# A change to a kernel

A Trainium2 kernel in raw Bass. Each change is traced through the code before it is run; then its result is given, and at the end why.

## The inputs

From the reference program:

~~~python
kernel_name = 'mk_dlrm_tower_d1_rec_r8_6a60c3'
~~~

The reference program's inputs, by name, type and shape:

~~~text
dense_ctx: float32 [512, 16]
ids: int32 [512, 39]
tbl_0: float32 [125000, 16]
tbl_1: float32 [1000, 16]
tbl_2: float32 [1000, 16]
tbl_3: float32 [1250, 16]
tbl_4: float32 [1250, 16]
tbl_5: float32 [1000, 16]
tbl_6: float32 [125000, 16]
tbl_7: float32 [125000, 16]
tbl_8: float32 [1250, 16]
tbl_9: float32 [1250, 16]
tbl_10: float32 [12500, 16]
tbl_11: float32 [1000, 16]
tbl_12: float32 [12500, 16]
tbl_13: float32 [125000, 16]
tbl_14: float32 [1250, 16]
tbl_15: float32 [1250, 16]
tbl_16: float32 [1000, 16]
tbl_17: float32 [1250, 16]
tbl_18: float32 [125000, 16]
tbl_19: float32 [1000, 16]
tbl_20: float32 [1000, 16]
tbl_21: float32 [1000, 16]
tbl_22: float32 [12500, 16]
tbl_23: float32 [1250, 16]
tbl_24: float32 [1250, 16]
tbl_25: float32 [1250, 16]
tbl_26: float32 [125000, 16]
tbl_27: float32 [1250, 16]
tbl_28: float32 [1000, 16]
tbl_29: float32 [125000, 16]
tbl_30: float32 [125000, 16]
tbl_31: float32 [12500, 16]
tbl_32: float32 [12500, 16]
tbl_33: float32 [1250, 16]
tbl_34: float32 [125000, 16]
tbl_35: float32 [1250, 16]
tbl_36: float32 [1000, 16]
tbl_37: float32 [1000, 16]
tbl_38: float32 [12500, 16]
W_top1: float32 [400, 512]
b_top1: float32 [512]
W_top2: float32 [512, 256]
b_top2: float32 [256]
W_top3: float32 [256, 1]
L0_rec_f0: float32 [1521, 128]
L0_rec_f1: float32 [4992, 128]
L0_rec_f2: float32 [4992, 128]
~~~

## The kernel

This version passes the check below.

~~~python
import numpy as np
import concourse.bass as bass
from concourse import mybir
from contextlib import ExitStack
B, F, D, M = 512, 39, 16, 128
P = 128
BLOCKS = B // P
TB = P // D
CHUNKS = 4
TILES = 4
CPOS = TILES * P
CB = TILES * TB
SH = 3
NT = 7
NSHIFT = (F + 1) // 2
FR = F + 1
PR = SH * FR
XR = SH * (NT - 1) + PR
NR = 4
STORES = -(-XR // F)
BPOS = P * D
FG = 4
NG = 10
ZF = TB * F
ZC = ZF + TB
PAD = 2 * TB
H1, H2 = 512, 256
DC = 16
def fields(g):
    return range(FG * g, min(FG * (g + 1), F))
ACT_GROUPS = [0, 2, 4, 5, 7, 9]
DVE_GROUPS = [1, 3, 6, 8]
NA, ND = len(ACT_GROUPS), len(DVE_GROUPS)
DVE_FIELDS = sum(len(fields(g)) for g in DVE_GROUPS)
POOL_GROUPS = 4
FOLDS = POOL_GROUPS
YA = 3
SUMS = 5
SLOTS = TILES * NG
Z_G = 3
ZOUT_G = 4
SUM_G = {1: 0, 3: 1, 4: 2, 6: 3, 8: 4, 9: 5}
T_SLOT = {(2, 30): 0, (2, 32): 1, (2, 35): 2, (2, 37): 3}
X0T_SLOT = 8
PROD_SLOT = {9 + 5 * t // 2: t for t in range(NT)}
L0_SLOT = {14 + 5 * t // 2: t for t in range(NT)}
X1_SLOT = 31
EARLY = 16
def slots_back(k, n, back):
    return divmod(k * SLOTS + n - back, SLOTS)
def program(nc, ids, tables, w0a, w0b, w1, w2, wt1, bt1, wt2, bt2, wt3, ctx_t, ident_d, mask_d, x0d, out):
    f32 = mybir.dt.float32
    f32r = mybir.dt.float32r
    i32 = mybir.dt.int32
    ALU = mybir.AluOpType
    ACT = mybir.ActivationFunctionType
    AX = mybir.AxisListType
    stack = ExitStack()
    with stack:
        def sb(name, shape, dt=f32):
            return stack.enter_context(nc.sbuf_tensor(name, shape, dt))
        def pb(name):
            return stack.enter_context(nc.psum_tensor(name, [P, 512], f32))
        def sem(name):
            return stack.enter_context(nc.semaphore(name))
        w1h = sb("w1h", [P, F, M], f32r)
        w1l = sb("w1l", [P, F, M], f32r)
        w2s = sb("w2s", [P, F, M])
        z_all = sb("z_all", [P, F, PAD + B])
        w1raw = z_all[:, :, :].rearrange("p f b -> p (f b)")[:, 0:F * M]
        w0braw = z_all[0:PR, :, :].rearrange("p f b -> p (f b)")[:, F * M:F * M + NT * M]
        w0s = sb("w0s", [PR, NT, M])
        x1h = sb("x1h", [P, 2, CPOS], f32r)
        x1l = sb("x1l", [P, 2, CPOS], f32r)
        xs = sb("xs", [F, P, D])
        ident = sb("ident", [P, P])
        mask = sb("mask", [P, TB])
        bdiag = sb("bdiag", [P, TILES, ZC])
        x0t = sb("x0t", [P, 2, TILES, F + 1])
        cur1 = sb("cur1", [P, TILES, M])
        acc = sb("acc", [P, 2, 2, M])
        fold = sb("fold", [P, 2, FG * M])
        out0 = sb("out0", [P, B])
        out1 = sb("out1", [P, PAD + B])
        idx = sb("idx", [P, F], i32)
        b1c = sb("b1c", [P, H1 // P])
        b2c = sb("b2c", [P, H2 // P])
        w3c = sb("w3c", [P, H2 // P])
        ctx_sb = sb("ctx_sb", [DC, B])
        yrow = sb("yrow", [1, B])
        arena = sb("arena", [P, 6256])
        prod = arena[:, 0:3072].rearrange("p (s f m) -> p s f m", s=NA, f=FG)
        rep = arena[0:PR, 3072:3584]
        z = arena[0:PR, 3584:5632].rearrange("p (s n) -> p s n", s=NR)
        emb = arena[:, 5632:5632 + F * D].rearrange("p (f d) -> p f d", d=D)
        wt1_sb = arena[:, 3072:5120].rearrange("p (k n) -> p k n", k=4)
        wt2_sb = arena[:, 2048:3072].rearrange("p (k n) -> p k n", k=4)
        h1 = arena[:, 0:2048].rearrange("p (k n) -> p k n", k=4)
        out2 = arena[:, 5632:6144]
        h2 = fold
        ya = [pb(f"ya{i}") for i in range(YA)]
        yd = [pb("yd0"), pb("yd1")]
        c0 = pb("c0")
        misc = [pb("misc0"), pb("misc1")]
        first_banks = [ya[0], yd[0], ya[1], yd[1]]
        mlp_banks = [*ya, c0]
        idx_in = sem("idx_in")
        const_in = sem("const_in")
        w1_in = sem("w1_in")
        late_in = sem("late_in")
        wt1_in = sem("wt1_in")
        wt2_in = sem("wt2_in")
        emb_in = sem("emb_in")
        out_done = sem("out_done")
        startup = sem("startup")
        w0_ready = sem("w0_ready")
        w1h_ready = sem("w1h_ready")
        w1l_ready = sem("w1l_ready")
        emb_used = sem("emb_used")
        t_start = sem("t_start")
        gather_start = sem("gather_start")
        misc_full = sem("misc_full")
        misc_free = sem("misc_free")
        xs_ready = sem("xs_ready")
        x0t_ready = sem("x0t_ready")
        x0d_done = sem("x0d_done")
        rep_in = sem("rep_in")
        roll_in = [sem(f"roll_in{i}") for i in range(NR)]
        z_ready = sem("z_ready")
        l0_done = sem("l0_done")
        x1_hi = sem("x1_hi")
        x1_ready = sem("x1_ready")
        ya_full = sem("ya_full")
        yd_full = sem("yd_full")
        prod_ready = sem("prod_ready")
        acc_step = sem("acc_step")
        fold_step = sem("fold_step")
        bdiag_ready = sem("bdiag_ready")
        sum_step = sem("sum_step")
        cur1_ready = sem("cur1_ready")
        z_in = sem("z_in")
        o2_full = sem("o2_full")
        o2_ready = sem("o2_ready")
        h1_full = sem("h1_full")
        h1_ready = sem("h1_ready")
        h2_full = sem("h2_full")
        h2_ready = sem("h2_ready")
        y_full = sem("y_full")
        y_ready = sem("y_ready")
        block = stack.enter_context(nc.Block())
        def uses(last):
            order = []
            for k in range(CHUNKS):
                for n in range(SLOTS):
                    if n % NG == Z_G:
                        order.append(("z", k, n // NG))
                    if (k, n) in T_SLOT and not last:
                        order.append(("t", T_SLOT[k, n]))
                    if n == X0T_SLOT and not (last and k == CHUNKS - 1):
                        order.append(("x0t", k))
            return {what: n for n, what in enumerate(order)}
        USES = {False: uses(False), True: uses(True)}
        assert len(USES[False]) % 2 == 0
        def misc_use(bt, last, *what):
            n = 5 + USES[last][what]
            return bt * len(USES[False]) + n, misc[n % 2]
        LAST_USE = len(USES[False]) * (BLOCKS - 1) + 5 + len(USES[True])
        def rolled(k, t):
            return (k * NT + t) % NR, (k * NT + t) // NR
        @block.sync
        def _(sp):
            sp.dma_start(idx[:], ids[0:P, :]).then_inc(idx_in, 16)
            sp.dma_start(ident[:], ident_d).then_inc(const_in, 16)
            sp.dma_start(mask[:], mask_d).then_inc(const_in, 16)
            sp.dma_start(w0s[:].rearrange("p t m -> p (t m)"), w0a).then_inc(const_in, 16)
            sp.dma_start(w0braw, w0b).then_inc(const_in, 16)
            sp.dma_start(w1raw.rearrange("p (f m) -> p f m", m=M), w1.rearrange("(f g) m -> g f m", g=M)).then_inc(w1_in, 16)
            sp.dma_start(w2s[:], w2.rearrange("(f g) m -> g f m", g=M)).then_inc(late_in, 16)
            sp.dma_start(b1c[:], bt1).then_inc(late_in, 16)
            sp.dma_start(b2c[:], bt2).then_inc(late_in, 16)
            sp.dma_start(w3c[:], wt3).then_inc(late_in, 16)
            sp.dma_start(ctx_sb[:], ctx_t).then_inc(late_in, 16)
            def store_x0(bt, first, n):
                if first == 0:
                    sp.wait_ge(xs_ready, bt * 4 + 4)
                for row in range(0, XR, F):
                    rows = min(F, XR - row)
                    sp.dma_start(x0d[row:row + rows, bass.ds(bt * BPOS + first * D, n * D)],
                                 xs[0:rows, first:first + n, :].rearrange("p b d -> p (b d)")).then_inc(x0d_done, 16)
            def load_rolled(bt, k, c, first=False):
                cols = bass.ds(bt * BPOS + k * CPOS, CPOS)
                if not first:
                    sp.wait_ge(z_ready, c * NT)
                for j in range(SH):
                    sp.dma_start(rep[j * FR:(j + 1) * FR, :], x0d[0:FR, cols]).then_inc(rep_in, 16)
                for t in range(NT):
                    slot = rolled(k, t)[0]
                    if not (first and t < NR):
                        sp.wait_ge(l0_done, c * NT + t - NR + 1)
                    sp.dma_start(z[:, slot, :], x0d[SH * t:SH * t + PR, cols]).then_inc(roll_in[slot], 16)
            def next_indices(b):
                sp.wait_ge(emb_in, b * (16 * F))
                sp.dma_start(idx[:], ids[bass.ds(b * P, P), :]).then_inc(idx_in, 16)
            store_x0(0, 0, CB)
            sp.wait_ge(x0d_done, 16 * STORES)
            load_rolled(0, 0, 0, first=True)
            store_x0(0, CB, P - CB)
            sp.wait_ge(x0d_done, 2 * 16 * STORES)
            next_indices(1)
            def block_body(bt, following):
                for k in range(CHUNKS - 1):
                    load_rolled(bt, k + 1, bt * CHUNKS + (k + 1))
                if following > 1:
                    next_indices(bt + 2)
                if following > 0:
                    store_x0(bt + 1, 0, P)
                    sp.wait_ge(x0d_done, (bt + 3) * (16 * STORES))
                    load_rolled(bt + 1, 0, bt * CHUNKS + CHUNKS)
            with sp.Fori(0, BLOCKS - 2) as bt:
                block_body(bt, 2)
            block_body(BLOCKS - 2, 1)
            block_body(BLOCKS - 1, 0)
            sp.wait_ge(x1_ready, BLOCKS * CHUNKS)
            sp.dma_start(wt1_sb[:, 0:3, :], wt1[0:3 * P, :].rearrange("(k p) n -> p k n", p=P)).then_inc(wt1_in, 16)
            sp.dma_start(wt1_sb[0:DC, 3, :], wt1[3 * P:3 * P + DC, :]).then_inc(wt1_in, 16)
            sp.wait_ge(cur1_ready, BLOCKS * 16 + 2)
            sp.dma_start(wt2_sb, wt2.rearrange("(k p) n -> p k n", p=P)).then_inc(wt2_in, 16)
            sp.wait_ge(y_ready, 1)
            sp.dma_start(out.rearrange("b o -> o b"), yrow[:]).then_inc(out_done, 16)
            sp.wait_ge(out_done, 16)
        @block.gpsimd
        def _(pool):
            def gather(f):
                nc.gpsimd.indirect_dma_start(emb[:, f, :], None, tables[f],
                                             bass.IndirectOffsetOnAxis(ap=idx[:, f:f + 1], axis=0)).then_inc(emb_in, 16)
            pool.wait_ge(idx_in, 16)
            for f in range(F):
                gather(f)
            pool.wait_ge(idx_in, 32)
            pool.wait_ge(emb_used, 1)
            for f in range(EARLY):
                gather(f)
            def tile_sum(tau, q, extra):
                s = q % 2
                total = fold[:, s, :]
                base = (tau + 1) * FOLDS
                def group(j):
                    return prod[:, j, :, :].rearrange("p f m -> p (f m)")
                extra()
                pool.wait_ge(prod_ready, tau * NA + (YA + 2))
                pool.wait_ge(cur1_ready, tau + 1)
                nc.gpsimd.tensor_tensor(total, group(0), group(1), ALU.add).then_inc(fold_step, 1)
                for j in range(2, POOL_GROUPS):
                    extra()
                    pool.wait_ge(prod_ready, tau * NA + (YA + j + 1))
                    pool.wait_ge(fold_step, base + j - 1)
                    nc.gpsimd.tensor_tensor(total, total, group(j), ALU.add).then_inc(fold_step, 1)
                extra()
                pool.wait_ge(fold_step, base + POOL_GROUPS - 1)
                nc.gpsimd.tensor_tensor(fold[:, s, 0:2 * M], fold[:, s, 0:2 * M], fold[:, s, 2 * M:4 * M],
                                        ALU.add).then_inc(fold_step, 1)
            def block_body(bt, following):
                rest = list(range(EARLY, F)) if following > 0 else []
                early = list(range(EARLY)) if following > 1 else []
                for t in range(CHUNKS * TILES):
                    if t == 12 and early:
                        pool.wait_ge(idx_in, bt * 16 + 48)
                        pool.wait_ge(emb_used, bt + 2)
                        pool.sem_inc(gather_start, 1)
                        rest = early
                    def extra():
                        if rest:
                            gather(rest.pop(0))
                    tile_sum(bt * 16 + t, t % TILES, extra)
            with pool.Fori(0, BLOCKS - 2) as bt:
                block_body(bt, 2)
            block_body(BLOCKS - 2, 1)
            block_body(BLOCKS - 1, 0)
        @block.scalar
        def _(act):
            act.sem_inc(misc_free, 2)
            act.sem_inc(prod_ready, YA)
            act.wait_ge(w1_in, 16)
            nc.scalar.activation(w1h[:].rearrange("p f m -> p (f m)"), w1raw, ACT.Copy).then_inc(w1h_ready, 1)
            def t_out(n, j, use):
                bank = use[1]
                act.wait_ge(misc_full, use[0] + 1)
                nc.scalar.activation(xs[:, :, 4 * j:4 * j + 4], bank[0:F, :].rearrange("p (d b) -> p b d", d=4), ACT.Copy)\
                    .then_inc(xs_ready, 1)
                act.wait_ge(xs_ready, n)
                act.sem_inc(misc_free, 1)
            def x0t_out(c, par, use, first=False):
                act.wait_ge(misc_full, use[0] + 1)
                if not first:
                    act.wait_ge(acc_step, c * (TILES * DVE_FIELDS) + (1 - TILES) * DVE_FIELDS)
                nc.scalar.activation(x0t[:, par, :, 0:F], use[1][:, 0:TILES * F].rearrange("p (q f) -> p q f", f=F),
                                     ACT.Copy).then_inc(x0t_ready, 1)
                act.wait_ge(x0t_ready, c + 1)
                act.sem_inc(misc_free, 1)
            def x1_hi_out(c, par):
                act.wait_ge(l0_done, c * NT + NT)
                nc.scalar.activation(x1h[:, par, :], c0[:], ACT.Copy).then_inc(x1_hi, 1)
            def z_out(col, use, cnt):
                act.wait_ge(misc_full, use[0] + 1)
                bank = use[1]
                nc.scalar.activation(z_all[:, :, bass.ds(col, TB)].rearrange("p f b -> p b f"),
                                     bank[:, 0:ZF].rearrange("p (b f) -> p b f", f=F), ACT.Copy).then_inc(z_in, 1)
                nc.scalar.activation(out1[:, bass.ds(col, TB)], bank[:, ZF:ZC], ACT.Copy).then_inc(z_in, 1)
                act.wait_ge(z_in, cnt)
                act.sem_inc(misc_free, 1)
            def products(tau, k, q, j):
                g = ACT_GROUPS[j]
                n = tau * NA + j
                bank = ya[j % YA]
                act.wait_ge(ya_full, n + 1)
                if j < POOL_GROUPS:
                    act.wait_ge(fold_step, tau * FOLDS + max(j, 1))
                else:
                    act.wait_ge(sum_step, tau * SUMS + 2 * (j - POOL_GROUPS + 1))
                for i, f in enumerate(fields(g)):
                    last = nc.scalar.activation(prod[:, j, i, :], bank[:, i * M:(i + 1) * M], ACT.Copy,
                                                scale=x0t[:, k % 2, q, f:f + 1])
                last.then_inc(prod_ready, 1)
            for j in range(4):
                t_out(j + 1, j, (j, first_banks[j]))
            x0t_out(0, 0, (4, misc[0]), first=True)
            x1_hi_out(0, 0)
            def block_body(bt, last):
                for k in range(CHUNKS):
                    ahead = not (last and k == CHUNKS - 1)
                    c = bt * CHUNKS + k
                    par = (k + 1) % 2
                    for n in range(SLOTS):
                        q, g = divmod(n, NG)
                        tau = bt * 16 + (k * TILES + q)
                        if g == ZOUT_G:
                            z_out(bt * P + (k * TILES + q) * TB, misc_use(bt, last, "z", k, q), tau * 2 + 2)
                        if not last and slots_back(k, n, 1) in T_SLOT:
                            j = T_SLOT[slots_back(k, n, 1)]
                            t_out(bt * 4 + 4 + j + 1, j, misc_use(bt, last, "t", j))
                        if ahead and n == X0T_SLOT + 1:
                            x0t_out(c + 1, par, misc_use(bt, last, "x0t", k))
                        if ahead and n == X1_SLOT:
                            x1_hi_out(c + 1, par)
                        if g in ACT_GROUPS:
                            products(tau, k, q, ACT_GROUPS.index(g))
            with act.Fori(0, BLOCKS - 1) as bt:
                block_body(bt, False)
            block_body(BLOCKS - 1, True)
            for i in range(2):
                z_out(B + i * TB, (LAST_USE + i, misc[(LAST_USE + i) % 2]), 2 * (BLOCKS * 16 + 1 + i))
            act.wait_ge(late_in, 16 * 5)
            for i in range(H1 // P):
                act.wait_ge(h1_full, i + 1)
                nc.scalar.activation(h1[:, i, :], mlp_banks[i][:], ACT.Relu, bias=b1c[:, i:i + 1])\
                    .then_inc(h1_ready, 1)
            for i in range(H2 // P):
                act.wait_ge(h2_full, i + 1)
                nc.scalar.activation(h2[:, i, :], yd[i][:], ACT.Relu, bias=b2c[:, i:i + 1]).then_inc(h2_ready, 1)
        @block.vector
        def _(dve):
            nc.vector.memset(cur1[:, 2:4, :], 0.0).then_inc(startup, 1)
            nc.vector.memset(acc[:, 1, :, :], 0.0).then_inc(startup, 1)
            nc.vector.memset(fold[:, 1, 0:2 * M], 0.0).then_inc(startup, 1)
            nc.vector.memset(bdiag[:, 2:4, :], 0.0).then_inc(startup, 1)
            nc.vector.memset(prod[:, 4:6, :, :], 0.0).then_inc(startup, 1)
            dve.wait_ge(startup, 5)
            dve.sem_inc(cur1_ready, 1)
            dve.sem_inc(fold_step, FOLDS)
            dve.sem_inc(acc_step, DVE_FIELDS)
            dve.sem_inc(bdiag_ready, 2)
            dve.wait_ge(const_in, 16 * 4)
            for q in range(TILES):
                nc.vector.tensor_copy(bdiag[:, q, ZF:ZC], mask[:]).then_inc(startup, 1)
            nc.vector.tensor_tensor(w0s[:].rearrange("p t m -> p (t m)"), w0s[:].rearrange("p t m -> p (t m)"), w0braw,
                                    ALU.add).then_inc(w0_ready, 1)
            dve.wait_ge(w1h_ready, 1)
            nc.vector.tensor_tensor(w1l[:].rearrange("p f m -> p (f m)"), w1raw,
                                    w1h[:].rearrange("p f m -> p (f m)").bitcast(f32), ALU.subtract).then_inc(w1l_ready, 1)
            def pair_products(bt, k, c, t):
                slot, loads = rolled(k, t)
                dve.wait_ge(rep_in, c * (16 * SH) + 16 * SH)
                dve.wait_ge(roll_in[slot], bt * (CHUNKS * NT // NR * 16) + (loads + 1) * 16)
                nc.vector.tensor_tensor(z[:, slot, :], z[:, slot, :], rep, ALU.mult).then_inc(z_ready, 1)
            def x1_lo_out(c, par, sample):
                dve.wait_ge(x1_hi, c + 1)
                nc.vector.tensor_tensor(x1l[:, par, :], c0[:], x1h[:, par, :].bitcast(f32), ALU.subtract)
                nc.vector.tensor_reduce(out0[:, bass.ds(sample, CB)], c0[:].rearrange("p (b d) -> p b d", d=D),
                                        AX.X, ALU.add).then_inc(x1_ready, 1)
            def add_up(tau, q, step):
                both = acc[:, q % 2, :, :].rearrange("p c m -> p (c m)")
                g4 = prod[:, 4, :, :].rearrange("p f m -> p (f m)")
                g5 = prod[:, 5, :, :].rearrange("p f m -> p (f m)")
                if step == 0:
                    dve.wait_ge(acc_step, (tau + 2) * DVE_FIELDS)
                    dve.wait_ge(prod_ready, tau * NA + (YA + 5))
                elif step == 2:
                    dve.wait_ge(prod_ready, tau * NA + (YA + 6))
                elif step == 4:
                    dve.wait_ge(fold_step, (tau + 2) * FOLDS)
                if step > 0:
                    dve.wait_ge(sum_step, (tau + 1) * SUMS + step)
                if step == 3:
                    nc.vector.tensor_tensor(both[:, 0:M], both[:, 0:M], g5[:, 2 * M:3 * M], ALU.add).then_inc(sum_step, 1)
                elif step < SUMS:
                    part = (g4[:, 0:2 * M], g4[:, 2 * M:4 * M], g5[:, 0:2 * M], None, fold[:, q % 2, 0:2 * M])[step]
                    nc.vector.tensor_tensor(both, both, part, ALU.add).then_inc(sum_step, 1)
                else:
                    nc.vector.tensor_tensor(cur1[:, q, :], both[:, 0:M], both[:, M:2 * M], ALU.add).then_inc(cur1_ready, 1)
            def make_bdiag(c, tau, k, q):
                dve.wait_ge(x0t_ready, c + 1)
                xt = x0t[:, k % 2, q, 0:F].unsqueeze(1).broadcast_to([P, TB, F])
                mk = mask[:].unsqueeze(2).broadcast_to([P, TB, F])
                nc.vector.tensor_tensor(bdiag[:, q, 0:ZF].rearrange("p (b f) -> p b f", f=F), xt, mk, ALU.mult)\
                    .then_inc(bdiag_ready, 1)
            def accumulate(tau, k, q, j):
                g = DVE_GROUPS[j]
                n = tau * ND + j
                bank = yd[j % 2]
                step = (tau + 1) * DVE_FIELDS + sum(len(fields(x)) for x in DVE_GROUPS[:j])
                dve.wait_ge(yd_full, n + 1)
                if j == 0:
                    dve.wait_ge(cur1_ready, tau + 1)
                for i, f in enumerate(fields(g)):
                    s = x0t[:, k % 2, q, f:f + 1]
                    y = bank[:, i * M:(i + 1) * M]
                    a = acc[:, q % 2, i % 2, :]
                    if j == 0 and i < 2:
                        last = nc.vector.tensor_scalar(a, y, s, None, ALU.mult)
                    else:
                        dve.wait_ge(acc_step, step + i - 1)
                        last = nc.vector.scalar_tensor_tensor(out=a, in0=y, scalar=s, in1=a, op0=ALU.mult, op1=ALU.add)
                    last.then_inc(acc_step, 1)
            for t in range(NT):
                pair_products(0, 0, 0, t)
            x1_lo_out(0, 0, 0)
            def block_body(bt, last):
                for k in range(CHUNKS):
                    ahead = not (last and k == CHUNKS - 1)
                    c = bt * CHUNKS + k
                    nk = (k + 1) % CHUNKS
                    nbt = bt + 1 if k == CHUNKS - 1 else bt
                    for n in range(SLOTS):
                        q, g = divmod(n, NG)
                        tau = bt * 16 + (k * TILES + q)
                        if g == 0:
                            dve.wait_ge(z_in, tau * 2)
                            make_bdiag(c, tau, k, q)
                        if ahead and n in PROD_SLOT:
                            pair_products(nbt, nk, c + 1, PROD_SLOT[n])
                        if ahead and n == X1_SLOT + 1:
                            x1_lo_out(c + 1, (k + 1) % 2, bt * P + (k + 1) * CB)
                        if g in DVE_GROUPS:
                            accumulate(tau, k, q, DVE_GROUPS.index(g))
                        if g in SUM_G:
                            add_up(tau - 1, (q - 1) % TILES, SUM_G[g])
            with dve.Fori(0, BLOCKS - 1) as bt:
                block_body(bt, False)
            block_body(BLOCKS - 1, True)
            for step in range(SUMS + 1):
                add_up(BLOCKS * 16 - 1, 3, step)
            dve.wait_ge(o2_full, 1)
            nc.vector.tensor_copy(out2, misc[1][:]).then_inc(o2_ready, 1)
            dve.wait_ge(y_full, 1)
            nc.vector.tensor_copy(yrow[:], misc[0][0:1, :]).then_inc(y_ready, 1)
        @block.tensor
        def _(pe):
            mm = nc.tensor.matmul
            def transpose_embeddings(j, bank):
                for i in range(4):
                    d = 4 * j + i
                    last = nc.tensor.transpose(bank[0:F, i * P:(i + 1) * P], emb[:, :, d], ident[:])
                last.then_inc(misc_full, 1)
            def x0t_mm(bt1, k, use):
                pe.wait_ge(xs_ready, bt1 * 4 + 4)
                pe.wait_ge(misc_free, use[0] + 1)
                pe.sem_inc(t_start, 1)
                xv = xs[:].rearrange("p b d -> p (b d)")
                for q in range(TILES):
                    last = nc.tensor.transpose(use[1][:, q * F:(q + 1) * F], xv[:, k * CPOS + q * P:k * CPOS + (q + 1) * P],
                                               ident[0:F, 0:F])
                last.then_inc(misc_full, 1)
            def l0_mm(c, k, t):
                if t == 0:
                    pe.wait_ge(x1_ready, c)
                pe.wait_ge(z_ready, c * NT + t + 1)
                mm(c0[:], w0s[:, t, :], z[:, rolled(k, t)[0], :], start=(t == 0), stop=(t == NT - 1)).then_inc(l0_done, 1)
            def l1_mm(tau, k, q, g):
                f0, nf = fields(g)[0], len(fields(g))
                par = k % 2
                hi = x1h[:, par, q * P:(q + 1) * P]
                lo = x1l[:, par, q * P:(q + 1) * P]
                wh = w1h[:, f0:f0 + nf, :].rearrange("p f m -> p (f m)")
                wl = w1l[:, f0:f0 + nf, :].rearrange("p f m -> p (f m)")
                if g in ACT_GROUPS:
                    j = ACT_GROUPS.index(g)
                    bank, full, n = ya[j % YA], ya_full, tau * NA + j
                    pe.wait_ge(prod_ready, n + 1)
                else:
                    j = DVE_GROUPS.index(g)
                    bank, full, n = yd[j % 2], yd_full, tau * ND + j
                    done = sum(len(fields(x)) for x in DVE_GROUPS[:j - 1]) if j else -len(fields(DVE_GROUPS[-1]))
                    pe.wait_ge(acc_step, (tau + 1) * DVE_FIELDS + done)
                o = bank[:, 0:nf * M]
                mm(o, hi, wh, start=True, stop=False)
                mm(o, hi, wl, start=False, stop=False)
                mm(o, lo, wh, start=False, stop=True).then_inc(full, 1)
            def z_mm(slot, q, use):
                pe.wait_ge(misc_free, use[0] + 1)
                pe.wait_ge(bdiag_ready, slot + 1)
                pe.wait_ge(cur1_ready, slot + 1)
                mm(use[1][:, 0:ZC], cur1[:, q, :], bdiag[:, q, :], start=True, stop=True).then_inc(misc_full, 1)
            pe.wait_ge(const_in, 16 * 4)
            pe.wait_ge(emb_in, 16 * F)
            for j in range(4):
                transpose_embeddings(j, first_banks[j])
            pe.wait_ge(misc_full, 4)
            pe.sem_inc(emb_used, 1)
            x0t_mm(0, 0, (4, misc[0]))
            pe.wait_ge(w0_ready, 1)
            for t in range(NT):
                l0_mm(0, 0, t)
            pe.wait_ge(w1h_ready, 1)
            pe.wait_ge(w1l_ready, 1)
            pe.wait_ge(startup, 9)
            def block_body(bt, last):
                for k in range(CHUNKS):
                    ahead = not (last and k == CHUNKS - 1)
                    c = bt * CHUNKS + k
                    nk = (k + 1) % CHUNKS
                    nbt = bt + 1 if k == CHUNKS - 1 else bt
                    pe.wait_ge(x1_ready, c + 1)
                    for n in range(SLOTS):
                        q, g = divmod(n, NG)
                        tau = bt * 16 + (k * TILES + q)
                        if g == Z_G:
                            z_mm(tau, (q - 2) % TILES, misc_use(bt, last, "z", k, q))
                        if not last and (k, n) in T_SLOT:
                            j = T_SLOT[k, n]
                            use = misc_use(bt, last, "t", j)
                            if j == 0:
                                pe.wait_ge(emb_in, bt * (16 * F) + 32 * F)
                                pe.wait_ge(x0d_done, (bt + 2) * (16 * STORES))
                            pe.wait_ge(misc_free, use[0] + 1)
                            pe.sem_inc(t_start, 1)
                            transpose_embeddings(j, use[1])
                            if j == 3:
                                pe.wait_ge(misc_full, use[0] + 1)
                                pe.sem_inc(emb_used, 1)
                        if ahead and n == X0T_SLOT:
                            x0t_mm(nbt, nk, misc_use(bt, last, "x0t", k))
                        if ahead and n in L0_SLOT:
                            l0_mm(c + 1, nk, L0_SLOT[n])
                        l1_mm(tau, k, q, g)
            with pe.Fori(0, BLOCKS - 1) as bt:
                block_body(bt, False)
            block_body(BLOCKS - 1, True)
            pe.wait_ge(late_in, 16 * 5)
            pe.wait_ge(wt1_in, 32)
            pe.wait_ge(prod_ready, BLOCKS * 16 * NA + YA)
            pe.wait_ge(x1_ready, BLOCKS * CHUNKS)
            for i in range(H1 // P):
                cols = slice(i * P, (i + 1) * P)
                mm(mlp_banks[i][:], wt1_sb[:, 0, cols], out0[:], start=True, stop=False)
                mm(mlp_banks[i][:], wt1_sb[0:DC, 3, cols], ctx_sb[:], start=False, stop=False)
                if i < 2:
                    z_mm(BLOCKS * 16 + i, 2 + i, (LAST_USE + i, misc[(LAST_USE + i) % 2]))
            pe.wait_ge(z_in, 2 * (BLOCKS * 16 + 2))
            for f in range(F):
                last = mm(misc[1][:], w2s[:, f, :], z_all[:, f, PAD:], start=(f == 0), stop=(f == F - 1))
            last.then_inc(o2_full, 1)
            for i in range(H1 // P):
                mm(mlp_banks[i][:], wt1_sb[:, 1, i * P:(i + 1) * P], out1[:, PAD:], start=False, stop=False)
            pe.wait_ge(o2_ready, 1)
            for i in range(H1 // P):
                mm(mlp_banks[i][:], wt1_sb[:, 2, i * P:(i + 1) * P], out2, start=False, stop=True).then_inc(h1_full, 1)
            pe.wait_ge(acc_step, (BLOCKS * 16 + 1) * DVE_FIELDS)
            pe.wait_ge(wt2_in, 16)
            for kk in range(H1 // P):
                pe.wait_ge(h1_ready, kk + 1)
                for i in range(H2 // P):
                    last = mm(yd[i][:], wt2_sb[:, kk, i * P:(i + 1) * P], h1[:, kk, :], start=(kk == 0),
                              stop=(kk == H1 // P - 1))
                    if kk == H1 // P - 1:
                        last.then_inc(h2_full, 1)
            for kk in range(H2 // P):
                pe.wait_ge(h2_ready, kk + 1)
                last = mm(misc[0][0:1, :], w3c[:, kk:kk + 1], h2[:, kk, :], start=(kk == 0), stop=(kk == H2 // P - 1))
            last.then_inc(y_full, 1)
def pair_rows():
    f = np.arange(F)
    return [(f * F + (f + s) % F, ((f + s) % F) * F + f) for s in range(NSHIFT)]
def kernel(**inputs):
    import concourse.bacc as _bacc
    from concourse.bass_utils import run_bass_kernel_spmd as _run
    a = {k: np.ascontiguousarray(v) for k, v in inputs.items()}
    w0 = a["L0_rec_f0"]
    w0a = np.zeros((PR, NT, M), w0.dtype)
    w0b = np.zeros((PR, NT, M), w0.dtype)
    for s, (ra, rb) in enumerate(pair_rows()):
        t, j = divmod(s, SH)
        w0a[j * FR:j * FR + F, t] = w0[ra]
        if s:
            w0b[j * FR:j * FR + F, t] = w0[rb]
    mask = (np.arange(P)[:, None] // D == np.arange(TB)[None, :]).astype(np.float32)
    arrays = {"ids": a["ids"]}
    for f in range(F):
        arrays[f"tbl_{f}"] = a[f"tbl_{f}"]
    arrays.update(
        w0a=w0a.reshape(PR, NT * M), w0b=w0b.reshape(PR, NT * M), w1=a["L0_rec_f1"], w2=a["L0_rec_f2"],
        wt1=a["W_top1"], bt1=np.ascontiguousarray(a["b_top1"].reshape(-1, P).T),
        wt2=a["W_top2"], bt2=np.ascontiguousarray(a["b_top2"].reshape(-1, P).T),
        wt3=np.ascontiguousarray(a["W_top3"].reshape(-1, P).T), ctx_t=np.ascontiguousarray(a["dense_ctx"].T),
        ident=np.eye(P, dtype=np.float32), mask=mask)
    nc = _bacc.Bacc("TRN2", target_bir_lowering=False, num_devices=1)
    d = {k: nc.dram_tensor(f"in_{k}", v.shape, mybir.dt.from_np(v.dtype), kind="ExternalInput").ap()
         for k, v in arrays.items()}
    out = nc.dram_tensor("out_y", (B, 1), mybir.dt.float32, kind="ExternalOutput").ap()
    x0d = nc.dram_tensor("x0_rolling", (XR, B * D), mybir.dt.float32, kind="Internal").ap()
    program(nc, d["ids"], [d[f"tbl_{f}"] for f in range(F)], d["w0a"], d["w0b"], d["w1"], d["w2"], d["wt1"], d["bt1"],
            d["wt2"], d["bt2"], d["wt3"], d["ctx_t"], d["ident"], d["mask"], x0d, out)
    r = _run(nc, [{f"in_{k}": v for k, v in arrays.items()}], core_ids=[0])
    return r.results[0]["out_y"]
~~~

## The check

Each version is built for the chip and then run in the instruction-level simulator with its race detector on. The run must end, and the outputs must be finite and agree with the reference within bounds. A version can fail by a data race, a semaphore race, a deadlock, NaN or inf, wrong values, a read of memory that it has not written, or a refusal by the build. The simulator fills memory that was never written with NaN and refuses most reads of bytes that still belong to an earlier tile. The race detector takes semaphore waits and drains, with what follows from them, as order. Queue order serves between TensorE's matmuls and transposes, except in the row-tile case below; on another engine it does not order a compute instruction's write after an earlier compute instruction's read, whatever the distance. It also counts as data races, when nothing orders them, two engines on one PSUM bank and 32-partition quadrant, reads included; two matmuls from different row tiles of one tiling mode into one bank and quadrant; and two Pool instructions in which different Q7 cores both read or both write the same 16 partitions, the cores being counted from each operand's start partition. A wait on an engine's compute instruction covers its earlier compute instructions. Most reads of SBUF or PSUM bytes last written under another tensor's name are refused, padding included.

## Change 1, to the kernel above

~~~diff
--- before.py
+++ after.py
@@ -45,6 +45,7 @@
 PROD_SLOT = {9 + 5 * t // 2: t for t in range(NT)}
 L0_SLOT = {14 + 5 * t // 2: t for t in range(NT)}
 X1_SLOT = 31
+WARM = (3, 2)
 EARLY = 16
 def slots_back(k, n, back):
     return divmod(k * SLOTS + n - back, SLOTS)
@@ -119,6 +120,8 @@
         emb_used = sem("emb_used")
         t_start = sem("t_start")
         gather_start = sem("gather_start")
+        first_full = sem("first_full")
+        first_in = [sem(f"first_in{t}") for t in range(NT)]
         misc_full = sem("misc_full")
         misc_free = sem("misc_free")
         xs_ready = sem("xs_ready")
@@ -130,6 +133,7 @@
         l0_done = sem("l0_done")
         x1_hi = sem("x1_hi")
         x1_ready = sem("x1_ready")
+        c0_read = sem("c0_read")
         ya_full = sem("ya_full")
         yd_full = sem("yd_full")
         prod_ready = sem("prod_ready")
@@ -162,11 +166,19 @@
         USES = {False: uses(False), True: uses(True)}
         assert len(USES[False]) % 2 == 0
         def misc_use(bt, last, *what):
-            n = 5 + USES[last][what]
+            n = 1 + USES[last][what]
             return bt * len(USES[False]) + n, misc[n % 2]
-        LAST_USE = len(USES[False]) * (BLOCKS - 1) + 5 + len(USES[True])
+        LAST_USE = len(USES[False]) * (BLOCKS - 1) + 1 + len(USES[True])
         def rolled(k, t):
-            return (k * NT + t) % NR, (k * NT + t) // NR
+            return (k * NT + t) % NR
+        def roll_loads(k, t):
+            first_chunk = len(range(rolled(k, t), NT, NR))
+            return (k * NT + t) // NR + 1 - first_chunk
+        first_tiles = [z[:, t, :] if t < NR else arena[0:PR, (t - NR) * CPOS:(t - NR + 1) * CPOS] for t in range(NT)]
+        def product_tile(k, t):
+            return z[:, rolled(k, t), :]
+        def transposed(bank):
+            return bank[0:F, :].rearrange("p (d b) -> p b d", d=4)
         @block.sync
         def _(sp):
             sp.dma_start(idx[:], ids[0:P, :]).then_inc(idx_in, 16)
@@ -180,41 +192,46 @@
             sp.dma_start(b2c[:], bt2).then_inc(late_in, 16)
             sp.dma_start(w3c[:], wt3).then_inc(late_in, 16)
             sp.dma_start(ctx_sb[:], ctx_t).then_inc(late_in, 16)
-            def store_x0(bt, first, n):
-                if first == 0:
-                    sp.wait_ge(xs_ready, bt * 4 + 4)
+            def store_x0(bt):
+                sp.wait_ge(xs_ready, bt * 4 + 4)
                 for row in range(0, XR, F):
                     rows = min(F, XR - row)
-                    sp.dma_start(x0d[row:row + rows, bass.ds(bt * BPOS + first * D, n * D)],
-                                 xs[0:rows, first:first + n, :].rearrange("p b d -> p (b d)")).then_inc(x0d_done, 16)
-            def load_rolled(bt, k, c, first=False):
+                    sp.dma_start(x0d[row:row + rows, bass.ds(bt * BPOS, BPOS)],
+                                 xs[0:rows].rearrange("p b d -> p (b d)")).then_inc(x0d_done, 16)
+            def load_rolled(bt, k, c):
                 cols = bass.ds(bt * BPOS + k * CPOS, CPOS)
-                if not first:
-                    sp.wait_ge(z_ready, c * NT)
+                sp.wait_ge(z_ready, c * NT)
                 for j in range(SH):
                     sp.dma_start(rep[j * FR:(j + 1) * FR, :], x0d[0:FR, cols]).then_inc(rep_in, 16)
                 for t in range(NT):
-                    slot = rolled(k, t)[0]
-                    if not (first and t < NR):
-                        sp.wait_ge(l0_done, c * NT + t - NR + 1)
+                    slot = rolled(k, t)
+                    sp.wait_ge(l0_done, c * NT + t - NR + 1)
                     sp.dma_start(z[:, slot, :], x0d[SH * t:SH * t + PR, cols]).then_inc(roll_in[slot], 16)
             def next_indices(b):
                 sp.wait_ge(emb_in, b * (16 * F))
                 sp.dma_start(idx[:], ids[bass.ds(b * P, P), :]).then_inc(idx_in, 16)
-            store_x0(0, 0, CB)
+            next_indices(1)
+            sp.wait_ge(startup, 7)
+            sp.wait_ge(xs_ready, 4)
+            first_chunk = xs[:, 0:CB, :].rearrange("p b d -> p (b d)")
+            for j in range(SH):
+                sp.dma_start(rep[j * FR:j * FR + F, :], first_chunk).then_inc(first_in[0], 16)
+            for s in range(NSHIFT):
+                t, j = divmod(s, SH)
+                tile = first_tiles[t]
+                sp.dma_start(tile[j * FR:j * FR + F - s, :], first_chunk[s:F]).then_inc(first_in[t], 16)
+                if s:
+                    sp.dma_start(tile[j * FR + F - s:j * FR + F, :], first_chunk[0:s]).then_inc(first_in[t], 16)
+            store_x0(0)
             sp.wait_ge(x0d_done, 16 * STORES)
-            load_rolled(0, 0, 0, first=True)
-            store_x0(0, CB, P - CB)
-            sp.wait_ge(x0d_done, 2 * 16 * STORES)
-            next_indices(1)
             def block_body(bt, following):
                 for k in range(CHUNKS - 1):
                     load_rolled(bt, k + 1, bt * CHUNKS + (k + 1))
                 if following > 1:
                     next_indices(bt + 2)
                 if following > 0:
-                    store_x0(bt + 1, 0, P)
-                    sp.wait_ge(x0d_done, (bt + 3) * (16 * STORES))
+                    store_x0(bt + 1)
+                    sp.wait_ge(x0d_done, (bt + 2) * (16 * STORES))
                     load_rolled(bt + 1, 0, bt * CHUNKS + CHUNKS)
             with sp.Fori(0, BLOCKS - 2) as bt:
                 block_body(bt, 2)
@@ -283,10 +300,8 @@
             act.wait_ge(w1_in, 16)
             nc.scalar.activation(w1h[:].rearrange("p f m -> p (f m)"), w1raw, ACT.Copy).then_inc(w1h_ready, 1)
             def t_out(n, j, use):
-                bank = use[1]
                 act.wait_ge(misc_full, use[0] + 1)
-                nc.scalar.activation(xs[:, :, 4 * j:4 * j + 4], bank[0:F, :].rearrange("p (d b) -> p b d", d=4), ACT.Copy)\
-                    .then_inc(xs_ready, 1)
+                nc.scalar.activation(xs[:, :, 4 * j:4 * j + 4], transposed(use[1]), ACT.Copy).then_inc(xs_ready, 1)
                 act.wait_ge(xs_ready, n)
                 act.sem_inc(misc_free, 1)
             def x0t_out(c, par, use, first=False):
@@ -321,9 +336,10 @@
                     last = nc.scalar.activation(prod[:, j, i, :], bank[:, i * M:(i + 1) * M], ACT.Copy,
                                                 scale=x0t[:, k % 2, q, f:f + 1])
                 last.then_inc(prod_ready, 1)
-            for j in range(4):
-                t_out(j + 1, j, (j, first_banks[j]))
-            x0t_out(0, 0, (4, misc[0]), first=True)
+            for j in range(0, 4, 2):
+                act.wait_ge(first_full, j + 1)
+                nc.scalar.activation(xs[:, :, 4 * j:4 * j + 4], transposed(first_banks[j]), ACT.Copy).then_inc(xs_ready, 1)
+            x0t_out(0, 0, (0, misc[0]), first=True)
             x1_hi_out(0, 0)
             def block_body(bt, last):
                 for k in range(CHUNKS):
@@ -363,8 +379,10 @@
             nc.vector.memset(acc[:, 1, :, :], 0.0).then_inc(startup, 1)
             nc.vector.memset(fold[:, 1, 0:2 * M], 0.0).then_inc(startup, 1)
             nc.vector.memset(bdiag[:, 2:4, :], 0.0).then_inc(startup, 1)
-            nc.vector.memset(prod[:, 4:6, :, :], 0.0).then_inc(startup, 1)
-            dve.wait_ge(startup, 5)
+            nc.vector.memset(prod[:, :, :, :], 0.0).then_inc(startup, 1)
+            nc.vector.memset(rep, 0.0).then_inc(startup, 1)
+            nc.vector.memset(z, 0.0).then_inc(startup, 1)
+            dve.wait_ge(startup, 7)
             dve.sem_inc(cur1_ready, 1)
             dve.sem_inc(fold_step, FOLDS)
             dve.sem_inc(acc_step, DVE_FIELDS)
@@ -378,15 +396,14 @@
             nc.vector.tensor_tensor(w1l[:].rearrange("p f m -> p (f m)"), w1raw,
                                     w1h[:].rearrange("p f m -> p (f m)").bitcast(f32), ALU.subtract).then_inc(w1l_ready, 1)
             def pair_products(bt, k, c, t):
-                slot, loads = rolled(k, t)
-                dve.wait_ge(rep_in, c * (16 * SH) + 16 * SH)
-                dve.wait_ge(roll_in[slot], bt * (CHUNKS * NT // NR * 16) + (loads + 1) * 16)
-                nc.vector.tensor_tensor(z[:, slot, :], z[:, slot, :], rep, ALU.mult).then_inc(z_ready, 1)
+                dve.wait_ge(rep_in, c * (16 * SH))
+                dve.wait_ge(roll_in[rolled(k, t)], bt * (CHUNKS * NT // NR * 16) + 16 * roll_loads(k, t))
+                nc.vector.tensor_tensor(product_tile(k, t), product_tile(k, t), rep, ALU.mult).then_inc(z_ready, 1)
             def x1_lo_out(c, par, sample):
                 dve.wait_ge(x1_hi, c + 1)
-                nc.vector.tensor_tensor(x1l[:, par, :], c0[:], x1h[:, par, :].bitcast(f32), ALU.subtract)
+                nc.vector.tensor_tensor(x1l[:, par, :], c0[:], x1h[:, par, :].bitcast(f32), ALU.subtract).then_inc(x1_ready, 1)
                 nc.vector.tensor_reduce(out0[:, bass.ds(sample, CB)], c0[:].rearrange("p (b d) -> p b d", d=D),
-                                        AX.X, ALU.add).then_inc(x1_ready, 1)
+                                        AX.X, ALU.add).then_inc(c0_read, 1)
             def add_up(tau, q, step):
                 both = acc[:, q % 2, :, :].rearrange("p c m -> p (c m)")
                 g4 = prod[:, 4, :, :].rearrange("p f m -> p (f m)")
@@ -431,8 +448,13 @@
                         dve.wait_ge(acc_step, step + i - 1)
                         last = nc.vector.scalar_tensor_tensor(out=a, in0=y, scalar=s, in1=a, op0=ALU.mult, op1=ALU.add)
                     last.then_inc(acc_step, 1)
+            for j in range(1, 4, 2):
+                dve.wait_ge(first_full, j + 1)
+                nc.vector.tensor_copy(xs[:, :, 4 * j:4 * j + 4], transposed(first_banks[j])).then_inc(xs_ready, 1)
             for t in range(NT):
-                pair_products(0, 0, 0, t)
+                loads = (SH if t == 0 else 0) + sum(2 if s else 1 for s in range(SH * t, min(SH * (t + 1), NSHIFT)))
+                dve.wait_ge(first_in[t], 16 * loads)
+                nc.vector.tensor_tensor(first_tiles[t], first_tiles[t], rep, ALU.mult).then_inc(z_ready, 1)
             x1_lo_out(0, 0, 0)
             def block_body(bt, last):
                 for k in range(CHUNKS):
@@ -466,11 +488,11 @@
         @block.tensor
         def _(pe):
             mm = nc.tensor.matmul
-            def transpose_embeddings(j, bank):
+            def transpose_embeddings(j, bank, full):
                 for i in range(4):
                     d = 4 * j + i
                     last = nc.tensor.transpose(bank[0:F, i * P:(i + 1) * P], emb[:, :, d], ident[:])
-                last.then_inc(misc_full, 1)
+                last.then_inc(full, 1)
             def x0t_mm(bt1, k, use):
                 pe.wait_ge(xs_ready, bt1 * 4 + 4)
                 pe.wait_ge(misc_free, use[0] + 1)
@@ -480,11 +502,11 @@
                     last = nc.tensor.transpose(use[1][:, q * F:(q + 1) * F], xv[:, k * CPOS + q * P:k * CPOS + (q + 1) * P],
                                                ident[0:F, 0:F])
                 last.then_inc(misc_full, 1)
-            def l0_mm(c, k, t):
+            def l0_mm(c, t, tile):
                 if t == 0:
-                    pe.wait_ge(x1_ready, c)
+                    pe.wait_ge(c0_read, c)
                 pe.wait_ge(z_ready, c * NT + t + 1)
-                mm(c0[:], w0s[:, t, :], z[:, rolled(k, t)[0], :], start=(t == 0), stop=(t == NT - 1)).then_inc(l0_done, 1)
+                mm(c0[:], w0s[:, t, :], tile, start=(t == 0), stop=(t == NT - 1)).then_inc(l0_done, 1)
             def l1_mm(tau, k, q, g):
                 f0, nf = fields(g)[0], len(fields(g))
                 par = k % 2
@@ -510,19 +532,25 @@
                 pe.wait_ge(bdiag_ready, slot + 1)
                 pe.wait_ge(cur1_ready, slot + 1)
                 mm(use[1][:, 0:ZC], cur1[:, q, :], bdiag[:, q, :], start=True, stop=True).then_inc(misc_full, 1)
+            def warm_up(n):
+                for _ in range(n):
+                    mm(c0[:], ident[0:PR, :], w0s[:, 0:4, :].rearrange("p t m -> p (t m)"), start=True, stop=True)
             pe.wait_ge(const_in, 16 * 4)
+            pe.wait_ge(w0_ready, 1)
+            pe.wait_ge(emb_in, 16 * (F - 6))
+            warm_up(WARM[0])
             pe.wait_ge(emb_in, 16 * F)
             for j in range(4):
-                transpose_embeddings(j, first_banks[j])
-            pe.wait_ge(misc_full, 4)
+                transpose_embeddings(j, first_banks[j], first_full)
+            pe.wait_ge(first_full, 4)
             pe.sem_inc(emb_used, 1)
-            x0t_mm(0, 0, (4, misc[0]))
-            pe.wait_ge(w0_ready, 1)
+            x0t_mm(0, 0, (0, misc[0]))
+            warm_up(WARM[1])
             for t in range(NT):
-                l0_mm(0, 0, t)
+                l0_mm(0, t, first_tiles[t])
             pe.wait_ge(w1h_ready, 1)
             pe.wait_ge(w1l_ready, 1)
-            pe.wait_ge(startup, 9)
+            pe.wait_ge(startup, 11)
             def block_body(bt, last):
                 for k in range(CHUNKS):
                     ahead = not (last and k == CHUNKS - 1)
@@ -540,17 +568,17 @@
                             use = misc_use(bt, last, "t", j)
                             if j == 0:
                                 pe.wait_ge(emb_in, bt * (16 * F) + 32 * F)
-                                pe.wait_ge(x0d_done, (bt + 2) * (16 * STORES))
+                                pe.wait_ge(x0d_done, (bt + 1) * (16 * STORES))
                             pe.wait_ge(misc_free, use[0] + 1)
                             pe.sem_inc(t_start, 1)
-                            transpose_embeddings(j, use[1])
+                            transpose_embeddings(j, use[1], misc_full)
                             if j == 3:
                                 pe.wait_ge(misc_full, use[0] + 1)
                                 pe.sem_inc(emb_used, 1)
                         if ahead and n == X0T_SLOT:
                             x0t_mm(nbt, nk, misc_use(bt, last, "x0t", k))
                         if ahead and n in L0_SLOT:
-                            l0_mm(c + 1, nk, L0_SLOT[n])
+                            l0_mm(c + 1, L0_SLOT[n], product_tile(nk, L0_SLOT[n]))
                         l1_mm(tau, k, q, g)
             with pe.Fori(0, BLOCKS - 1) as bt:
                 block_body(bt, False)
@@ -558,7 +586,7 @@
             pe.wait_ge(late_in, 16 * 5)
             pe.wait_ge(wt1_in, 32)
             pe.wait_ge(prod_ready, BLOCKS * 16 * NA + YA)
-            pe.wait_ge(x1_ready, BLOCKS * CHUNKS)
+            pe.wait_ge(c0_read, BLOCKS * CHUNKS)
             for i in range(H1 // P):
                 cols = slice(i * P, (i + 1) * P)
                 mm(mlp_banks[i][:], wt1_sb[:, 0, cols], out0[:], start=True, stop=False)
~~~

### Trace

1. The hunks in order.
- `WARM = (3, 2)`: warm-up matmul counts.
- New semaphores `first_full`, `first_in[0..6]`, `c0_read`.
- `misc_use` and `LAST_USE` start at 1 instead of 5. `rolled` returns only the slot. `roll_loads` counts loads without chunk 0. `first_tiles` are z slots 0-3 plus arena columns 0:1536.
- SP: `next_indices(1)` moves early. The first chunk goes SBUF to SBUF from `xs`. `store_x0` is whole-block, and `x0d_done` targets drop by one store.
- ACT: first transposes 0 and 2 go to `xs`. No `misc_free` increments come from them.
- DVE: memsets of all `prod`, `rep` and `z` (startup 7, then 11). Transposes 1 and 3 and the first products are here. `x1_ready` moves to the subtract and `c0_read` to the reduce.
- PE: `first_full` on the first transposes, warm-up matmuls into `c0`, a new wait `emb_in >= 16 * (F - 6)`, `c0_read` waits, startup 11.

2. Misc bank numbering. `misc_free` begins at 2. Use 0 (x0t, `misc[0]`) needs 1 and use 1 (`misc[1]`) needs 2. Use 2 needs 3, which `x0t_out` supplies after reading `misc[0]`. Parity is kept by `assert len(USES[False]) % 2 == 0`. `LAST_USE` shifts by the same 4, so ACT and PE agree at the tail.

3. First tiles: shapes and values. FR=40, F=39. For s=1 (t=0, j=1), rows 40:78 get `xs[1:39]` and row 78 gets `xs[0:1]`. That equals the old row (3t+40j+f) mod 39. For s=19 (t=6, j=1), rows 40:60 get `xs[19:39]` and rows 60:79 get `xs[0:19]`. Are rows 39, 79, 119 and the missing j=2 of t=6 unwritten? `memset(rep, 0.0)`, `memset(z, 0.0)` and `memset(prod[:, :, :, :], 0.0)` write them, and SP waits `startup, 7` before its DMAs. The wait cannot be met by the bdiag copies, which follow DVE's own wait for 7.

4. `first_in` counts. t=0 receives 3 rep loads, then 1+2+2, which is 8, and the wait is 16*8. t=1..5 give 6. t=6 gives 2+2=4. Each wait asks for the full total of its own semaphore, so no partial completion can meet it. `rep` is covered by the t=0 wait that DVE passes first.

5. Could ACT's products overwrite tiles 4-6, which lie on `prod` groups 0-2, while PE reads them? `x1_hi_out(0, 0)` waits `l0_done` 7 ahead of any `products` on ACT. Pool reads `prod` only after `prod_ready`.

6. Later rolled loads. c=1, t=0: m=7, slot 3, waits `l0_done` 4, so first tile 3 has been read. t=1: slot 0 waits 5. `rep` is overwritten only after `z_ready` 7. `roll_loads(1,0)` is 7//4+1-1=1, so 16. `roll_loads(1,1)` is 3-2=1. For bt=1, k=0, t=0 the target is 112+16*(1-2)=96. Slot 0 took 5 loads in block 0, so 96 is the sixth. Slot 3 took 6, and at t=3 the target is 112, the seventh. `rep_in` at c=1 is 48, exactly three loads.

7. `xs` is now written by ACT (j=0, 2) and DVE (j=1, 3), in disjoint 4-element strips. Every reader waits `xs_ready` 4, the total of both. The banks differ: ya for ACT, yd for DVE. `first_full` is incremented by PE alone, so targets 1 to 4 each have one meaning. PE reuses those banks after `xs_ready` 4 in `x0t_mm`.

8. Overwriting `xs` in block 1: PE waits `x0d_done, (bt + 1) * (16 * STORES)`, which is 64 at bt=0, the four stores of block 0. The chunk-0 DMAs were waited on by DVE through `first_in`, then `z_ready` and l0. `load_rolled(bt+1)` waits (bt+2)*64, and the total issued by then is the same.

9. `c0`. `l0_mm` waits `c0_read` c, raised by the reduce, which follows ACT's read through `x1_hi`. The tail also waits `c0_read` 16 before using `c0` as an MLP bank and `out0` as an operand. SP's `x1_ready` 16 guards only z/rep bytes, whose readers finished before `x1_hi`.

10. Warm-up operands: `ident[0:PR, :]` is [120,128] and `w0s[:, 0:4, :]` is [120,512], so the output is one bank. `const_in` 64 and `w0_ready` precede it. Nobody reads `c0` before l0's `start=True`, and K=120 in both keeps one row tile.

11. Deadlock in the prologue? `w0_ready` is raised by DVE before its `w1h_ready` wait, and ACT raises `w1h_ready` from `w1_in` alone. The first 39 gathers wait only `idx_in`. DVE then waits `first_full`, which PE raises after `emb_in`. No cycle appears.

12. The `emb_in` wait. Pool issues 39 gathers with no wait between them: `for f in range(F): gather(f)`, each `.then_inc(emb_in, 16)`. PE now has `pe.wait_ge(emb_in, 16 * (F - 6))`, 528 of 624. Which increments meet 528? Each gather posts 16 unit increments from SDMA engines finishing independently. The Trainium skill's page on DMA states that nothing orders DMAs across the 16 engines, and that two DMAs in flight on one semaphore let a later one's increments fill an earlier one's count. So 528 can be met by many different sets, partial gathers 33-38 included. Nothing orders the last six gathers' increments against this wait.

13. Does a neighbouring line make it harmless to the check? For data, yes: the warm-up reads no `emb`, and `pe.wait_ge(emb_in, 16 * F)` follows before the transposes. The semaphore condition itself remains, because the wait is for a partial count while unordered increments of the same semaphore are outstanding. The other DMA waits traced ask for everything issued so far: `const_in` 64, `x0d_done`, `rep_in`, `first_in`, `emb_in` 16*F.

14. Weighing. Data, counts, banks and initialisation all close. The one open place is step 12, present on every schedule since all 39 gathers are issued unguarded. The doubt is whether the detector takes one Pool queue's gathers as completing in order; if so, the change would pass. By the stated rule the forecast is a semaphore race at the 528 wait.

Verdict before the run: it fails with a semaphore race (chance of passing: 40 in 100).

### Result

The version failed with a semaphore race.

~~~text
SemaphoreRace: PE (I-6905) waits for semaphore $106 emb_in >= 528, which can be met by Pool (I-557) (incremented it to 16), Pool (I-560) (incremented it to 32), Pool (I-563) (incremented it to 48), Pool (I-566) (incremented it to 64), Pool (I-569) (incremented it to 80), Pool (I-572) (incremented it to 96), Pool (I-575) (incremented it to 112), Pool (I-578) (incremented it to 128), Pool (I-581) (incremented it to 144), Pool (I-584) (incremented it to 160), Pool (I-587) (incremented it to 176), Pool (I-590) (incremented it to 192), Pool (I-593) (incremented it to 208), Pool (I-596) (incremented it to 224), Pool (I-599) (incremented it to 240), Pool (I-602) (incremented it to 256), Pool (I-605) (incremented it to 272), Pool (I-608) (incremented it to 288), Pool (I-611) (incremented it to 304), Pool (I-614) (incremented it to 320), Pool (I-617) (incremented it to 336), Pool (I-620) (increme
~~~

## Trying a fix

Step 12 found it: PE (I-6905) waits for `emb_in` >= 528 while Pool's 39 unguarded gathers raise it to 624. The printed message is cut after I-620. The first 33 gathers need a semaphore of their own, so that their full count opens the warm-up without holding back the last six.

~~~diff
--- before.py
+++ after.py
@@ -47,4 +47,5 @@
 X1_SLOT = 31
 WARM = (3, 2)
+WARM_TAIL = 6
 EARLY = 16
 def slots_back(k, n, back):
@@ -113,4 +114,5 @@
         wt2_in = sem("wt2_in")
         emb_in = sem("emb_in")
+        warm_in = sem("warm_in")
         out_done = sem("out_done")
         startup = sem("startup")
@@ -209,6 +211,7 @@
                     sp.dma_start(z[:, slot, :], x0d[SH * t:SH * t + PR, cols]).then_inc(roll_in[slot], 16)
             def next_indices(b):
-                sp.wait_ge(emb_in, b * (16 * F))
+                sp.wait_ge(emb_in, b * (16 * F) + 16 * (WARM_TAIL - F))
                 sp.dma_start(idx[:], ids[bass.ds(b * P, P), :]).then_inc(idx_in, 16)
+            sp.wait_ge(warm_in, 16 * (F - WARM_TAIL))
             next_indices(1)
             sp.wait_ge(startup, 7)
@@ -248,10 +251,10 @@
         @block.gpsimd
         def _(pool):
-            def gather(f):
+            def gather(f, landed=emb_in):
                 nc.gpsimd.indirect_dma_start(emb[:, f, :], None, tables[f],
-                                             bass.IndirectOffsetOnAxis(ap=idx[:, f:f + 1], axis=0)).then_inc(emb_in, 16)
+                                             bass.IndirectOffsetOnAxis(ap=idx[:, f:f + 1], axis=0)).then_inc(landed, 16)
             pool.wait_ge(idx_in, 16)
             for f in range(F):
-                gather(f)
+                gather(f, warm_in if f < F - WARM_TAIL else emb_in)
             pool.wait_ge(idx_in, 32)
             pool.wait_ge(emb_used, 1)
@@ -538,7 +541,7 @@
             pe.wait_ge(const_in, 16 * 4)
             pe.wait_ge(w0_ready, 1)
-            pe.wait_ge(emb_in, 16 * (F - 6))
+            pe.wait_ge(warm_in, 16 * (F - WARM_TAIL))
             warm_up(WARM[0])
-            pe.wait_ge(emb_in, 16 * F)
+            pe.wait_ge(emb_in, 16 * WARM_TAIL)
             for j in range(4):
                 transpose_embeddings(j, first_banks[j], first_full)
@@ -568,5 +571,5 @@
                             use = misc_use(bt, last, "t", j)
                             if j == 0:
-                                pe.wait_ge(emb_in, bt * (16 * F) + 32 * F)
+                                pe.wait_ge(emb_in, bt * (16 * F) + 16 * (F + WARM_TAIL))
                                 pe.wait_ge(x0d_done, (bt + 1) * (16 * STORES))
                             pe.wait_ge(misc_free, use[0] + 1)
~~~

`warm_in` ends at 528, exactly what PE and SP ask of it, and `emb_in` reaches 96 after the first block. Its later targets are each 528 lower: 720 instead of 1248 at bt=0. SP waits for both semaphores before it overwrites `idx`, and PE before it transposes. The risks are a miscounted target, which would deadlock if too high, and a second race that this one hid; the recount of the prologue shows neither. Chance of passing: 86 in 100.

The patched version passed the check.

The run confirms that the patched version passes the check; it was not run on a chip. The patch cures the fault: `warm_in` is asked for its full 528, and `emb_in` for 96 before the first transposes. The last six gathers still need no wait before they are issued. SP's wait on both semaphores is the old order in two parts, and the price is one more semaphore. No run tested the hunks separately.

## Why change 1 failed

A wait for at least a count of DMA increments tolerates an increment it did not count only when that increment is ordered after the wait, or after the increments that it counted; the last six gathers had neither. The page on DMA in the Trainium skill states that nothing orders DMAs across the 16 engines. Before the change, PE's first wait on this semaphore asked for the full 624, and the second round of gathers was held back by `emb_used`.

On a chip. The early wait could only shift when the warm-up starts; its `c0` result is overwritten by `start=(t == 0)`, and `emb` is read after 624. Only the checker objects (not run on a chip).

The trace in hindsight. The forecast was right, though its chance of passing, 40 in 100, was high for a place found exactly. Steps 12 and 13 decided it and hold: the partial count is ambiguous, while the data is safe. The result settles step 14's doubt about whether the detector takes one Pool queue's gathers as completing in order: it does not. The patched version separates the counts and passes, as those steps would have it.

To carry over. When a wait is added for part of the total that several DMAs in flight post to one semaphore, check whether increments of the later DMAs can fill the count, even if the code behind the wait does not read their data.
